# A change to a kernel

A Trainium2 kernel in raw Bass. Each change is traced through the code before it is run; then its result is given, and at the end why.

## The inputs

From the reference program:

~~~python
kernel_name = 'mk_flamingo_gated_d2_seqx_r4_644b22'
~~~

The reference program's inputs, by name, type and shape:

~~~text
x: float32 [8, 256, 256]
ctx_1024: float32 [8, 77, 256]
g_xattn: float32 [2]
g_ffn: float32 [2]
L0_xattn_Wq: float32 [256, 256]
L0_xattn_Wkv: float32 [512, 256]
L0_xattn_Wout: float32 [256, 256]
L0_xattn_bout: float32 [256]
L0_ffn_w1: float32 [8, 256, 704]
L0_ffn_w3: float32 [8, 256, 704]
L0_ffn_w2: float32 [8, 704, 256]
L1_xattn_W_q: float32 [256, 256]
L1_xattn_b_q: float32 [256]
L1_xattn_W_k: float32 [256, 256]
L1_xattn_b_k: float32 [256]
L1_xattn_W_v: float32 [256, 256]
L1_xattn_b_v: float32 [256]
L1_xattn_W_o: float32 [256, 256]
L1_xattn_b_o: float32 [256]
L1_ffn_ln_g: float32 [256]
L1_ffn_ln_b: float32 [256]
L1_ffn_Wr: float32 [256, 7]
L1_ffn_W1: float32 [7, 256, 1024]
L1_ffn_W3: float32 [7, 256, 1024]
L1_ffn_W2: float32 [7, 1024, 256]
L1_ffn_W1s: float32 [256, 1024]
L1_ffn_W3s: float32 [256, 1024]
L1_ffn_W2s: float32 [1024, 256]
~~~

## The kernel

This version passes the check below. Parts that the changes do not touch are left out, as marked.

~~~python
from contextlib import ExitStack
import numpy as np
import concourse.bass as bass
from concourse import mybir
ALU = mybir.AluOpType
ACT = mybir.ActivationFunctionType
F32 = mybir.dt.float32
F32R = mybir.dt.float32r
I32 = mybir.dt.int32
AX_X = mybir.AxisListType.X
P = 128
B, S, D = 8, 256, 256
KT = D // P
HALVES = S // P
T = B * HALVES
# ... lines 16 to 21 left out
C0 = S // E0
M0 = 6
# ... lines 24 to 31 left out
def flamingo_program(nc, x, ctx_t, attn_w, rows, cols, gates, router_w, w_first, w_second, xe, ye, v_d, out):
    with ExitStack() as scope:
# ... lines 34 to 38 left out
        def sb(name, shape, dt=F32):
            size = int(np.prod(shape[1:])) * 4
            t = nc.alloc_sbuf_tensor_at(name, shape, dt, offset=place[0])
            place[0] += size + (-size) % 64
            return t
        xs = sb("residual", [P, T, D])
        act_hi = sb("act_hi", [P, KT, B * S], F32R)
        act_lo = sb("act_lo", [P, KT, B * S], F32R)
# ... lines 47 to 49 left out
        yh = sb("yh", [P, B, HALVES * D])
        ident = sb("ident", [P, P])
        before = sb("before", [P, P])
        ones = sb("ones", [P, P])
        head_mask = sb("head_mask", [P, HT])
        neg_half = sb("neg_half", [P, HALVES])
        eps_tile = sb("eps", [P, HALVES])
        row = sb("row", [P, 5, D])
        bias_cols = sb("bias_cols", [P, 2, 2, KT])
        gate = sb("gate", [P, 4])
# ... lines 60 to 65 stand in the diff
        xn = sb("xn", [P, HALVES, D])
        xn_t = sb("xn_t", [P, KT, S])
        ctx_all = sb("ctx_all", [P, KT, B * KV])
        kb = sb("kb", [P, 2, KT, SC])
        v_rows = sb("v_rows", [P, 2, D])
        v_blk = sb("v_blk", [P, KT * PT, P])
        prob = [sb(f"prob{u}", [P, PT * P]) for u in range(4)]
        prob_t = sb("prob_t", [P, KT * PT, S])
        first_hidden_end = phase + 3 * PIECE * 4 + (FT + M0) * CAP * 4
        assert place[0] <= first_hidden_end
# ... lines 76 to 85 left out
        stage = sb("stage", [P, KT, S])
        o_t = sb("o_t", [P, KT, S])
# ... lines 88 to 101 left out
        q_t = sb("q_t", [P, KT, S])
# ... lines 103 to 117 left out
        first = sb("first", [P, 2 * T])
# ... lines 119 to 128 left out
        def yg(k, t):
            if k == 1:
                return yh_rows[:, t * D:(t + 1) * D]
            n = B * S // 2 // D
            half = (act_hi, act_lo)[t // (KT * n)]
            return half[:, t // n % KT, t % n * D:(t % n + 1) * D].bitcast(F32)
        bank = [psum(f"bank{i}", [P, 512]) for i in range(2)]
        score = [psum(f"score{i}", [P, 1024]) for i in range(2)]
        bank_p = [psum(f"bank_p{i}", [P, 512]) for i in range(2)]
        banks = [bank[0][:], bank[1][:], score[0][:, 0:512], score[0][:, 512:], score[1][:, 0:512], score[1][:, 512:],
# ... lines 139 to 144 left out
        consts, masked, zeros, v_zero, tanh_done = sem("consts"), sem("masked"), sem("zeros"), sem("v_zero"), sem("tanh_done")
# ... lines 146 to 148 left out
        stats2_done, mv2_done, eps2_done, rstd2_done, xn2_ready, xn2t_psum, stage_ready, hi_ready, lo_ready = (
            sem(n) for n in ("stats2_done", "mv2_done", "eps2_done", "rstd2_done", "xn2_ready", "xn2t_psum",
                             "stage_ready", "hi_ready", "lo_ready"))
# ... lines 152 to 154 left out
        k_psum, kt_ready, kb_ready, q_psum, qt_ready = (sem(n) for n in ("k_psum", "kt_ready", "kb_ready", "q_psum", "qt_ready"))
# ... lines 156 to 159 left out
        x_ffn, xb_done = sem("x_ffn"), sem("xb_done")
        hi13, lo13, hi2, lo2, lo2_first = sem("hi13"), sem("lo13"), sem("hi2"), sem("lo2"), sem("lo2_first")
        gu_psum, silu_done, gu_free, hid_hi_done, hid_ready, tail_zero = (
            sem(n) for n in ("gu_psum", "silu_done", "gu_free", "hid_hi_done", "hid_ready", "tail_zero"))
        y0_psum, y0_done = sem("y0_psum"), sem("y0_done")
        ys_psum, ys_done = sem("ys_psum"), sem("ys_done")
        xe_load, xet_psum, xe_hi_done, xe_ready = sem("xe_load"), sem("xet_psum"), sem("xe_hi_done"), sem("xe_ready")
        yr_psum, yr_copied, y_stored = sem("yr_psum"), sem("yr_copied"), sem("y_stored")
        choice, route, e_done, pos_psum, slots_ready = sem("choice"), sem("route"), sem("e_done"), sem("pos_psum"), sem("slots_ready")
# ... lines 169 to 174 stand in the diff
        GU_SHARED = M0 * E0
        GU_ROUTED = GU_SHARED + FT * EARLY
        GU_LATE = GU_ROUTED + 2 * FT * E1
        STREAM = E1 + 2
        assert SLOTS * D % (P * B) == 0 and SLOTS * D // P // B <= B * HALVES * D
        def mm3(o, a_hi, a_lo, b_hi, b_lo, start, stop):
            nc.tensor.matmul(o, a_hi, b_hi, start=start, stop=False)
            nc.tensor.matmul(o, a_hi, b_lo, start=False, stop=False)
            return nc.tensor.matmul(o, a_lo, b_hi, start=False, stop=stop)
# ... lines 184 to 193 left out
        def _(sp):
# ... lines 195 to 214 left out
            def first_pieces(layer, b):
                if layer == 0:
                    zero_slots(b)
                    if isinstance(b, int) and b == 0:
                        for m in range(M0 + 3):
                            sp.dma_start(raw[:, m, :], w_first[0, m]).then_inc(raw_in[m], 16)
            def attention_loads(layer):
# ... lines 222 to 225 left out
                if layer == 0:
                    sp.wait_ge(k_psum, 1)
# ... lines 228 to 230 left out
                sp.wait_ge(v_zero, layer + 1)
# ... lines 232 to 243 left out
            sp.dma_start(gate[:], gates).then_inc(small_in, 16)
# ... lines 245 to 254 left out
            def gate_up_load(e, m):
                sp.wait_ge(lo13, M0 * (e - 1) + m + 1)
                sp.dma_start(raw[:, m, :], w_first[e, m]).then_inc(raw_in[m], 16)
            def down_load(e, j):
# ... lines 259 to 262 left out
                sp.dma_start(raw[:, M0 + j, :], w_first[e, M0 + j]).then_inc(raw_in[M0 + j], 16)
            for m in range(M0):
                gate_up_load(1, m)
            with sp.Fori(0, E0 - 2) as e:
                for m in range(M0):
# ... lines 268 to 272 left out
            for m in range(M0):
                sp.wait_ge(lo13, M0 * (E0 - 1) + m + 1)
# ... lines 275 to 280 left out
            for f in range(M0, FT):
# ... lines 282 to 326 left out
        def _(pe):
            def transpose4(o, src):
                for kt in range(KT):
                    for h in range(HALVES):
                        last = nc.tensor.transpose(o[:, kt * S + h * P:kt * S + (h + 1) * P],
                                                   src[:, h, kt * P:(kt + 1) * P], ident[:])
                return last
            def keys(layer):
                pe.wait_ge(wk_in, 16 * (layer + 1))
                pe.wait_ge(ctx_all_in, 16)
                for dt in range(KT):
                    for hf in range(2):
                        w = B * KV // 2
                        for kt in range(KT):
                            last = nc.tensor.matmul(score[dt][:, hf * 512:hf * 512 + w], wa[:, kt, K, dt * P:(dt + 1) * P],
                                                    ctx_all[:, kt, hf * w:(hf + 1) * w], start=kt == 0, stop=kt == KT - 1)
                last.then_inc(k_psum, 1)
            def norm_t(g):
                pe.wait_ge(xn_ready, g + 1)
                transpose4(bank[0], xn).then_inc(xnt_psum, 1)
            def norm2_t(g):
# ... lines 348 to 354 stand in the diff
                                                start=kt == 0, stop=kt == KT - 1)
                last.then_inc(logit_psum, 1)
            def scores(g, b, u, first):
                dt, qt = divmod(u, 2)
                if not (first and u < 2):
                    pe.wait_ge(sub_done, 4 * g + u - 1)
                for c in range(0, SC, 512):
                    w = min(512, SC - c)
                    last = nc.tensor.matmul(score[u % 2][:, c:c + w], q_t[:, dt, qt * P:(qt + 1) * P],
# ... lines 364 to 373 left out
            def weighted_values(g, dt):
                pe.wait_ge(pt_ready, 8 * g + 4 * dt + 4)
                pe.wait_ge(v_in[dt], 16 * HT * (g + 1))
                for j in range(PT):
                    last = nc.tensor.matmul(bank[1][:, dt * S:(dt + 1) * S], v_blk[:, dt * PT + j, :],
                                            prob_t[:, dt * PT + j, :], start=j == 0, stop=j == PT - 1)
                last.then_inc(pv_psum, 1)
            def project_out(g):
                pe.wait_ge(ot_ready, g + 1)
                for qt in range(HALVES):
                    for dt in range(KT):
                        last = nc.tensor.matmul(bank[1][:, qt * D:(qt + 1) * D], o_t[:, dt, qt * P:(qt + 1) * P],
                                                wa[:, dt, O, :], start=dt == 0, stop=dt == KT - 1)
                last.then_inc(o_psum, 1)
            def queries(g):
                pe.wait_ge(xnt_ready, g + 1)
                for dt in range(KT):
                    for kt in range(KT):
                        last = nc.tensor.matmul(bank[1][:, dt * S:(dt + 1) * S], wa[:, kt, Q, dt * P:(dt + 1) * P],
                                                xn_t[:, kt, :], start=kt == 0, stop=kt == KT - 1)
                last.then_inc(q_psum, 1)
            def values(g):
                pe.wait_ge(ctx_in, 16 * (g + 1))
                for kt in range(KT):
                    last = nc.tensor.matmul(bank[0][0:KV, 0:D], ctx_b[:, kt, :], wa[:, kt, V, :], start=kt == 0, stop=kt == KT - 1)
                last.then_inc(v_psum, 1)
            def attention_step(layer, b, n):
                g = b + B * layer
                start = layer == 0 and n == 0
                settled = n is None or n >= 2
# ... lines 404 to 412 left out
                if settled:
                    pe.wait_ge(v_ready, g + 1)
                    norm2_t(g - 2)
                scores(g, b, 2, start)
                if n != 0:
                    weighted_values(g - 1, 1)
                prob_transposes(g, 0)
                if layer == 1 and settled:
                    route_logits(g - 2, b - 2)
                scores(g, b, 3, start)
                if n != B - 1:
# ... lines 424 to 430 stand in the diff
                if n != 0:
                    project_out(g - 1)
                prob_transposes(g, 1)
                if n != B - 1:
                    if n != 0:
                        pe.wait_ge(x_new, g)
                    queries(g + 1)
                    values(g + 1)
            def attention(layer):
# ... lines 440 to 442 left out
                pe.wait_ge(wa_in, 16 * 3 * (layer + 1))
                queries(B * layer)
                values(B * layer)
                attention_step(layer, 0, 0)
                attention_step(layer, 1, 1)
                with pe.Fori(2, B - 1) as b:
                    attention_step(layer, b, None)
                attention_step(layer, B - 1, B - 1)
                g = B * layer + B - 1
# ... lines 452 to 458 stand in the diff
                prob_transposes(g, 3)
                if layer == 1:
                    route_logits(g - 1, B - 2)
                weighted_values(g, 1)
                project_out(g)
                if layer == 0:
                    keys(1)
                else:
                    shared_weights(0)
                    pe.wait_ge(lo_ready, B + PIECE // S)
# ... lines 469 to 475 stand in the diff
                if layer == 1:
                    shared_gate_up(0, 3)
                    route_logits(g, B - 1)
            def first_layer(e):
                for m in range(M0):
# ... lines 481 to 489 stand in the diff
                    last.then_inc(gu_psum, 1)
                pe.wait_ge(y0_done, e + 1)
                for k in range(M0):
                    j, c = k // 2, k % 2 * D
                    pe.wait_ge(hid_ready, M0 * e + k + 1)
                    if k % 2 == 0:
                        pe.wait_ge(hi2, 3 * e + j + 1)
                        if j == 0:
                            pe.wait_ge(lo2, e + 1)
                        else:
                            pe.wait_ge(lo2_first, 2 * e + j)
                    for h in range(HALVES):
                        last = mm3(bank_p[h][:, 0:D], hid_hi[:, k, h * P:(h + 1) * P], hid_lo[:, k, h * P:(h + 1) * P],
                                   w_hi[:, M0 + j, c:c + D], w_lo[:, M0 + j, c:c + D], k == 0, k == M0 - 1)
                last.then_inc(y0_psum, 1)
            def gate_up(n, f, width, rhs_hi, rhs_lo):
                for gu in range(2):
                    for kt in range(KT):
                        c = kt * 2 * P + gu * P
                        last = mm3(banks[2 + 2 * (f % 2) + gu][:, 0:width], w_hi[:, f, c:c + P], w_lo[:, f, c:c + P],
                                   rhs_hi[kt], rhs_lo[kt], kt == 0, kt == KT - 1)
# ... lines 511 to 521 left out
            def shared_gate_up(c, f):
                n = shared_base(c) + f
                pe.wait_ge(gu_free, n + 2)
                gate_up(n, f, PIECE, *([a[:, kt, c * PIECE:(c + 1) * PIECE] for kt in range(KT)] for a in (act_hi, act_lo)))
# ... lines 526 to 541 left out
            def slots_t(e, hf):
                pe.wait_ge(xe_load, 16 * (e + 1))
                for kt in range(KT):
                    n = 4 * e + KT * hf + kt
                    if not isinstance(e, int) or n >= KT:
                        pe.wait_ge(xe_ready, n - KT + 1)
                    for j in range(3):
                        last = nc.tensor.transpose(bank[kt][:, j * TR:(j + 1) * TR],
                                                   xe_in[:, 3 * hf + j, kt * P:(kt + 1) * P], ident[0:TR, 0:TR])
                    last.then_inc(xet_psum, 1)
            def expert(e, last_one):
                for hf in range(2):
                    pe.wait_ge(xe_ready, 4 * e + KT * hf + KT)
                    for f in range(FT):
# ... lines 556 to 560 left out
                        gate_up(n, f, HC, *([a[:, kt, hf * HC:(hf + 1) * HC] for kt in range(KT)] for a in (xe_hi, xe_lo)))
                        if hf == 1 and f == FT // 2 and not last_one:
                            slots_t(e + 1, 0)
                if not last_one:
                    slots_t(e + 1, 1)
                pe.wait_ge(hi2, 3 * E0 + 4 * (e + 1) + 4)
                pe.wait_ge(lo2, E0 + 4 * (e + 1) + 4)
                for j in range(TT):
                    pe.wait_ge(hid_ready, GU_ROUTED + 2 * FT * e + FT * (j // 3) + FT)
                    if not (isinstance(e, int) and e == 0 and j < 2):
                        pe.wait_ge(yr_copied, TT * e + j - 1)
                    down(bank_p[j % 2][0:TR, 0:D], j * TR, TR).then_inc(yr_psum, 1)
            pe.wait_ge(masked, 2)
            attention(0)
            pe.wait_ge(lo_ready, B)
            pe.wait_ge(hi_ready, B)
            with pe.Fori(0, E0) as e:
                first_layer(e)
            attention(1)
            for f in range(4, FT):
                shared_gate_up(0, f)
            pe.wait_ge(route, 1)
            pick_v = pick[:].rearrange("p c t e -> p (c t e)")
            nc.tensor.matmul(bank[0][:, 0:2 * T * E1], before[:], pick_v, start=True, stop=False)
            nc.tensor.matmul(bank[0][:, 0:2 * T * E1], ones[:], cum[1][:].rearrange("p g e -> p (g e)"),
                             start=False, stop=True).then_inc(pos_psum, 1)
            shared_down_weights(0)
            for j in range(4):
                shared_down(0, j)
            pe.wait_ge(lo_ready, 2 * B)
            pe.wait_ge(hi_ready, 2 * B)
# ... lines 592 to 604 left out
        def _(act):
            def split13(slot_f, n_load, at, width=PIECE):
                act.wait_ge(raw_in[slot_f], 16 * n_load)
                nc.scalar.activation(w_hi[:, at, 0:width], raw[:, slot_f, 0:width], ACT.Copy).then_inc(hi13, 1)
            def split2(slot_j, n_load, at):
                act.wait_ge(raw_in[slot_j], 16 * n_load)
                nc.scalar.activation(w_hi[:, at, :], raw[:, slot_j, :], ACT.Copy).then_inc(hi2, 1)
            def keys(layer):
                act.wait_ge(k_psum, layer + 1)
                w = B * KV // 2
                for dt in range(KT):
                    last = nc.scalar.activation(k_t[:, dt, :].rearrange("p (h n) -> p h n", h=2), score[dt][:].rearrange("p (h n) -> p h n", h=2)[:, :, 0:w], ACT.Identity,
                                                bias=bias_cols[:, layer, 1, dt:dt + 1])
                last.then_inc(kt_ready, 1)
            def norm_t(g):
                act.wait_ge(xnt_psum, g + 1)
                nc.scalar.activation(xn_t[:].rearrange("p k s -> p (k s)"), bank[0][:], ACT.Copy).then_inc(xnt_ready, 1)
            def norm2_t(g, first):
                act.wait_ge(xn2t_psum, g + 1)
                if not first:
# ... lines 625 to 632 stand in the diff
                for dt in range(KT):
                    last = nc.scalar.activation(q_t[:, dt, :], bank[1][:, dt * S:(dt + 1) * S], ACT.Identity,
                                                bias=bias_cols[:, layer, 0, dt:dt + 1])
                last.then_inc(qt_ready, 1)
            def exps(g, u):
                act.wait_ge(sub_done, 4 * g + u + 1)
                pv = prob[u][:, 0:SC]
                nc.scalar.activation(pv, pv, ACT.Exp).then_inc(exp_done, 1)
            def probs_t(g, u):
                dt, qt = divmod(u, 2)
                for grp, (j, n) in enumerate(((0, 3), (3, 2))):
                    act.wait_ge(pt_psum, 8 * g + 2 * u + grp + 1)
                    at = dt * PT + j
                    nc.scalar.activation(prob_t[:, at:at + n, qt * P:(qt + 1) * P],
                                         bank_p[grp][:, 0:n * P].rearrange("p (j n) -> p j n", j=n), ACT.Copy).then_inc(pt_ready, 1)
            def out_t(g):
                act.wait_ge(pv_psum, KT * g + KT)
                nc.scalar.activation(o_t[:].rearrange("p k s -> p (k s)"), bank[1][:], ACT.Copy).then_inc(ot_ready, 1)
            def attention_step(layer, b, n):
                g = b + B * layer
                settled = n is None or n >= 2
                exps(g, 0)
                if n != 0:
                    probs_t(g - 1, 2)
                    probs_t(g - 1, 3)
                if layer == 1 and settled:
                    keep_rows(b - 2, g - 2)
                if settled:
# ... lines 661 to 667 stand in the diff
                probs_t(g, 0)
                if layer == 1 and n in (0, 1):
                    split13(M0 + n, piece13_slot_load(0, M0 + n), M0 + n)
                if layer == 0 and settled:
                    p = bass.ds(b - 2, 1)
                    nc.scalar.activation(w_hi[:, p, :], raw[:, p, :], ACT.Copy).then_inc(hi13, 1)
# ... lines 674 to 679 stand in the diff
                elif layer == 1:
                    for j in range(4):
                        split2(j, piece2_slot_load(0, j), FT + j)
            def keep_rows(b, g):
                act.wait_ge(xn2_ready, g + 1)
# ... lines 685 to 690 stand in the diff
                queries(layer, B * layer)
                if layer == 1:
                    act.wait_ge(y0_psum, E0)
                attention_step(layer, 0, 0)
                attention_step(layer, 1, 1)
                if layer == 0:
                    for m in range(M0):
                        act.wait_ge(raw_in[m], 16)
                    attention_step(layer, 2, 2)
                with act.Fori(3 if layer == 0 else 2, B - 1) as b:
                    attention_step(layer, b, None)
                attention_step(layer, B - 1, B - 1)
                g = B * layer + B - 1
                probs_t(g, 2)
                if layer == 1:
# ... lines 706 to 722 stand in the diff
                nc.scalar.activation(silu[0:rows_n, buf, 0:width], src, ACT.Silu).then_inc(silu_done, 1)
# ... lines 724 to 730 stand in the diff
                act.wait_ge(y0_psum, e + 1)
                for h in range(HALVES):
                    for j in range(B // HALVES):
                        last = nc.scalar.activation(
                            yh[i * C0:(i + 1) * C0, h * (B // HALVES) + j, bass.ds(part * D, D)], bank_p[h][j * C0:(j + 1) * C0, 0:D], ACT.Copy)
                last.then_inc(y0_done, 1)
            def shared_silu(c, f):
                base = GU_SHARED + FT * c if c < EARLY else GU_LATE + FT * (c - EARLY)
                silu_of(base + f, f % 2, banks[2 + 2 * (f % 2)], P, PIECE)
# ... lines 740 to 746 left out
            def expert(e, last_one):
                for hf in range(2):
                    for f in range(FT):
                        silu_of(GU_ROUTED + 2 * FT * e + FT * hf + f, f % 2, banks[2 + 2 * (f % 2)][:, 0:HC], P, HC)
                        if hf == 0 and f < 4:
                            split2(f, piece2_slot_load(e + 1, f), FT + f)
                        if hf == 1:
                            split13(f, piece13_slot_load(e + 2, f), f)
                        if hf == 1 and f == FT // 2 and not last_one:
                            slots_hi(e + 1, 0)
                if not last_one:
                    slots_hi(e + 1, 1)
            def slots_hi(e, hf):
# ... lines 760 to 765 stand in the diff
            act.wait_ge(zero_out, 16 * B)
            per = E0 // HALVES
            with act.Fori(0, HALVES) as part:
                for i in range(per):
                    first_layer(per * part + i, i, part)
            attention(1)
            for f in range(3, FT):
                shared_silu(0, f)
            act.wait_ge(e_done, 1)
            nc.scalar.activation(e_dif[:], e_dif[:], ACT.Exp).then_inc(e_done, 1)
# ... lines 776 to 784 left out
        def _(dve):
# ... lines 786 to 788 left out
            def row_stats(src, st, st_sem, m, m_sem, g):
                for h in range(HALVES):
                    last = nc.vector.bn_stats(st[:, h, :], src(h))
# ... lines 792 to 799 left out
            def norm_stats(layer, b, first):
# ... lines 801 to 805 left out
                if not first:
# ... lines 807 to 809 left out
            def normalise(src, dst, m, r, r_sem, done, g):
                dve.wait_ge(r_sem, g + 1)
                for h in range(HALVES):
                    last = nc.vector.tensor_scalar(dst[:, h, :], src(h), m[:, h, 0:1], r[:, h:h + 1], ALU.subtract, ALU.mult)
                last.then_inc(done, 1)
            def norm(layer, b, first):
                g = b + B * layer
                if not first:
                    dve.wait_ge(xnt_psum, g)
                normalise(lambda h: xs_row(b, h), xn, mv, rstd, rstd_done, xn_ready, g)
            def norm2(layer, b, g, first):
                if not first:
                    dve.wait_ge(xn2t_psum, g)
# ... lines 823 to 825 left out
            def norm3(b, g):
                dve.wait_ge(mv3_done, b + 1)
                for h in range(HALVES):
                    last = nc.vector.scalar_tensor_tensor(out=xn2[:, h, :], in0=xn2[:, h, :], scalar=mv3[:, h, 0:1], in1=row[:, 3, :],
                                                          op0=ALU.subtract, op1=ALU.mult)
                last.then_inc(h_step, 1)
                dve.wait_ge(rstd3_done, b + 1)
                dve.wait_ge(h_step, b + 1)
                for h in range(HALVES):
                    last = nc.vector.scalar_tensor_tensor(out=xn2[:, h, :], in0=xn2[:, h, :], scalar=rstd3[:, h:h + 1], in1=row[:, 4, :],
                                                          op0=ALU.mult, op1=ALU.add)
                last.then_inc(xn2_ready, 1)
# ... lines 838 to 843 left out
            def max_sub(g, u, start):
# ... lines 845 to 849 left out
                nc.vector.tensor_tensor(by_row(prob[u]), by_row(score[u % 2]), mx[:, u].unsqueeze(1).to_broadcast([P, KV, HT]),
                                        ALU.subtract).then_inc(sub_done, 1)
# ... lines 852 to 856 left out
            def values(layer, b, n):
# ... lines 858 to 862 left out
                ins = (nc.vector.tensor_tensor(o, bank[0][0:KV, 0:D], row[0:KV, 2, :], ALU.add) if layer == 1
                       else nc.vector.tensor_copy(o, bank[0][0:KV, 0:D]))
                ins.then_inc(v_ready, 1)
            def add_attention(layer, b, g):
# ... lines 867 to 869 left out
                nc.vector.scalar_tensor_tensor(out=two, in0=bank[1][:], scalar=tanh_gate[:, layer:layer + 1], in1=two,
                                               op0=ALU.mult, op1=ALU.add).then_inc(x_new, 1)
            def norm2_stats(b, g, first):
                dve.wait_ge(x_new, g + 1)
                if not first:
# ... lines 875 to 879 left out
                carry(b)
                row_stats(lambda h: xn2[:, h, :], stats3, stats3_done, mv3, mv3_done, b)
            def keep_logits(b):
                dve.wait_ge(logit_psum, b + 1)
                nc.vector.tensor_copy(logits[:, bass.ds(b * HALVES, HALVES), :],
                                      bank[0][:, 0:HALVES * 8].rearrange("p (h e) -> p h e", h=HALVES)).then_inc(logit_done, 1)
            def attention_step(layer, b, n):
                g = b + B * layer
                start = layer == 0 and n == 0
# ... lines 889 to 894 stand in the diff
                    norm_stats(layer, b + 1, False)
                sums(g, 0)
                max_sub(g, 1, start)
                if more:
                    norm(layer, b + 1, False)
                max_sub(g, 2, start)
                sums(g, 1)
                if layer == 1 and settled:
                    keep_logits(b - 2)
                sums(g, 2)
                max_sub(g, 3, start)
                if n != 0:
                    add_attention(layer, b - 1, g - 1)
                    norm2_stats(b - 1, g - 1, layer == 0 and n == 1)
                sums(g, 3)
                if n != 0:
                    norm2(layer, b - 1, g - 1, layer == 0 and n == 1)
                    if layer == 1:
# ... lines 913 to 919 stand in the diff
                    nc.vector.memset(p[:, SC:], 0.0)
                nc.vector.memset(v_blk[:], 0.0).then_inc(v_zero, 1)
# ... lines 922 to 932 stand in the diff
                with dve.Fori(2, B - 1) as b:
                    attention_step(layer, b, None)
                attention_step(layer, B - 1, B - 1)
                g = B * layer + B - 1
                if layer == 1:
                    keep_logits(B - 2)
# ... lines 939 to 945 stand in the diff
                    for f in range(1, 4):
                        shared_hidden(0, f)
                    keep_logits(B - 1)
            def hidden(n, buf, up, rows_n, at, f, width):
                dve.wait_ge(silu_done, n + 1)
                dve.wait_ge(hid_ready, n) if not isinstance(n, int) or n > 0 else None
                nc.vector.tensor_tensor(prod[0:rows_n, 0:width], silu[0:rows_n, buf, 0:width], up, ALU.mult).then_inc(gu_free, 1)
                dve.wait_ge(gu_free, n + 4)
                nc.vector.tensor_copy(hid_hi[0:rows_n, f, at:at + width], prod[0:rows_n, 0:width]).then_inc(hid_hi_done, 1)
                dve.wait_ge(hid_hi_done, n + 1)
                nc.vector.tensor_tensor(hid_lo[0:rows_n, f, at:at + width], prod[0:rows_n, 0:width],
                                        hid_hi[0:rows_n, f, at:at + width].bitcast(F32), ALU.subtract).then_inc(hid_ready, 1)
# ... lines 958 to 965 stand in the diff
                        nc.vector.tensor_tensor(w_lo[:, M0 + j, :], raw[:, M0 + j, :], w_hi[:, M0 + j, :].bitcast(F32),
                                                ALU.subtract).then_inc(lo2_first, 1)
            def shared_hidden(c, f):
                n = (GU_SHARED + FT * c if c < EARLY else GU_LATE + FT * (c - EARLY)) + f
                hidden(n, f % 2, banks[2 + 2 * (f % 2) + 1], P, 0, f, PIECE)
            def shared_add(c, j):
                dve.wait_ge(ys_psum, 4 * c + j + 1)
                two = xs[:, 4 * c + j, :]
                nc.vector.scalar_tensor_tensor(out=two, in0=bank_p[j % 2][:, 0:D], scalar=tanh_gate[:, 3:4], in1=two,
# ... lines 975 to 980 left out
            def slots_lo(e, hf):
                for kt in range(KT):
                    dve.wait_ge(xe_hi_done, 4 * e + KT * hf + kt + 1)
                    nc.vector.tensor_tensor(xe_lo[:, kt, hf * HC:(hf + 1) * HC], bank[kt][:, 0:HC],
                                            xe_hi[:, kt, hf * HC:(hf + 1) * HC].bitcast(F32), ALU.subtract).then_inc(xe_ready, 1)
            def expert(e, last_one):
                for hf in range(2):
                    for f in range(FT):
                        hidden(GU_ROUTED + 2 * FT * e + FT * hf + f, f % 2, banks[2 + 2 * (f % 2) + 1][:, 0:HC], P, hf * HC, f, HC)
# ... lines 990 to 998 left out
            def routing_choices():
# ... lines 1000 to 1008 left out
                for c in range(2):
                    src = lv if c == 0 else cand[:]
                    step(nc.vector.tensor_reduce(top[:, c, :], src, AX_X, ALU.max))
                    step(nc.vector.tensor_tensor(eq[:], src, top[:, c, :].unsqueeze(2).to_broadcast(wide), ALU.is_equal))
# ... lines 1013 to 1017 left out
                nc.vector.tensor_tensor(e_dif[:], top[:, 1, :], top[:, 0, :], ALU.subtract).then_inc(e_done, 1)
# ... lines 1019 to 1032 left out
            def routing_slots(steps):
# ... lines 1034 to 1039 left out
                step(nc.vector.tensor_tensor(cum[0][:], bank[0][:, 0:2 * T * E1].rearrange("p (g e) -> p g e", e=E1), flat, ALU.mult))
                step(nc.vector.tensor_reduce(pos[:], cum[0][:], AX_X, ALU.add))
                step(nc.vector.tensor_tensor(cum[0][:], flat, base_e[:].unsqueeze(1).to_broadcast([P, 2 * T, E1]), ALU.mult))
                step(nc.vector.tensor_reduce(first[:], cum[0][:], AX_X, ALU.add))
                step(nc.vector.tensor_scalar(keep[:], pos[:], float(CAP), None, ALU.is_lt))
                step(nc.vector.tensor_tensor(slot[:], pos[:], first[:], ALU.add))
# ... lines 1046 to 1048 left out
                dve.wait_ge(e_done, 2)
                step(nc.vector.tensor_scalar(den[:], e_dif[:], 1.0, None, ALU.add))
                step(nc.vector.reciprocal(gates12[:, 0, :], den[:]))
                step(nc.vector.tensor_tensor(gates12[:, 1, :], gates12[:, 0, :], e_dif[:], ALU.mult))
                nc.vector.scalar_tensor_tensor(out=weight[:], in0=gates12[:].rearrange("p c t -> p (c t)"), scalar=tanh_gate[:, 3:4],
                                               in1=keep[:], op0=ALU.mult, op1=ALU.mult).then_inc(slots_ready, 1)
            clear_attention()
            dve.wait_ge(v_zero, 1)
            dve.wait_ge(tanh_done, 1)
            for layer in range(2):
# ... lines 1059 to 1066 stand in the diff
            dve.sem_inc(gu_free, 3)
            dve.sem_inc(y0_done, 1)
            with dve.Fori(0, E0) as e:
                first_layer(e)
            attention(1)
            routing_choices()
            for f in range(4, FT):
                shared_hidden(0, f)
            steps = [0]
            routing_slots(steps)
# ... lines 1077 to 1107 left out
        def _(pool):
# ... lines 1109 to 1132 left out
            def act_low(b, g):
                pool.wait_ge(hi_ready, g + 1)
                settle(pool)
                nc.gpsimd.tensor_tensor(act_lo[:, :, bass.ds(b * S, S)], stage[:], act_hi[:, :, bass.ds(b * S, S)].bitcast(F32),
                                        ALU.subtract).then_inc(lo_ready, 1)
            def low(slot_f, at):
                return nc.gpsimd.tensor_tensor(w_lo[:, at, :], raw[:, slot_f, :], w_hi[:, at, :].bitcast(F32), ALU.subtract)
            def attention_step(layer, b, n):
                g = b + B * layer
                settled = n is None or n >= 2
# ... lines 1143 to 1150 left out
                if settled:
                    act_low(b - 2, g - 2)
                normalise_probs(g, 2)
                if layer == 1 and n in (0, 1):
                    low13(PIECES0 + M0 + n, M0 + n, M0 + n)
                if layer == 0 and settled:
# ... lines 1157 to 1159 left out
                    nc.gpsimd.tensor_tensor(w_lo[:, p, :].rearrange("p a n -> p (a n)"), raw[:, p, :].rearrange("p a n -> p (a n)"),
                                            w_hi[:, p, :].rearrange("p a n -> p (a n)").bitcast(F32), ALU.subtract).then_inc(lo13, 1)
# ... lines 1162 to 1166 left out
            def attention(layer):
                rstd_of(mv, rstd, eps_done, rstd_done, B * layer, mv_done)
                add_out_bias(layer, 0)
                pool.wait_ge(kt_ready, layer + 1)
# ... lines 1171 to 1174 left out
                    attention_step(layer, b, None)
                attention_step(layer, B - 1, B - 1)
                g = B * layer + B - 1
                act_low(B - 2, g - 1)
                if layer == 1:
                    for j in range(2):
                        low2(3 * E0 + j, j, FT + j)
                rstd_of(mv2, rstd2, eps2_done, rstd2_done, g, mv2_done)
                if layer == 1:
# ... lines 1184 to 1190 stand in the diff
            def low2(n, slot_j, at):
                pool.wait_ge(hi2, n + 1)
                low(slot_j, at).then_inc(lo2, 1)
            def first_layer(e):
                pool.wait_ge(hi2, 3 * e + 1)
                low(M0, M0).then_inc(lo2, 1)
                for m in range(M0):
                    low13(M0 * (e + 1) + m, m, m)
            def expert(e):
# ... lines 1200 to 1250 left out
def kernel(**inputs):
    import concourse.bacc as bacc
    from concourse.bass_utils import run_bass_kernel_spmd
    a = {k: np.asarray(v) for k, v in inputs.items()}
    f32 = np.float32
    def pad(t, rows):
        return np.concatenate([t, np.zeros((rows - t.shape[0],) + t.shape[1:], f32)]) if t.shape[0] < rows else t
    def attention_weights(*w):
        return np.stack([m.T for m in w], 1).reshape(KT, P, 4, D)
    def gate_up_pieces(w1, w3, n):
        g, u = (w[:, :n * P].reshape(KT, P, n, P) for w in (w1, w3))
        return [np.stack([g[:, :, f], u[:, :, f]], 2).transpose(1, 0, 2, 3).reshape(P, PIECE) for f in range(n)]
    def down_pieces(w2, n):
        w = pad(w2, n * 2 * P).reshape(n, 2, P, D)
        return [w[j].transpose(1, 0, 2).reshape(P, PIECE) for j in range(n)]
    first = []
# ... lines 1267 to 1273 stand in the diff
    zero = np.zeros(D, f32)
    wkv = a["L0_xattn_Wkv"]
    def on_rows(*v):
        return np.broadcast_to(np.stack(v), (P, len(v), v[0].shape[0]))
    def columns(v):
        return v.reshape(KT, P).T
    arrays = {
        "x_d": a["x"].reshape(T, P, D).transpose(1, 0, 2),
        "ctx_d": a["ctx_1024"].reshape(B * KV, D).T.reshape(KT, P, B, KV),
        "attn_w_d": np.stack([attention_weights(a["L0_xattn_Wq"], wkv[:D], wkv[D:], a["L0_xattn_Wout"]),
                              attention_weights(a["L1_xattn_W_q"], a["L1_xattn_W_k"], a["L1_xattn_W_v"], a["L1_xattn_W_o"])]),
        "rows_d": on_rows(a["L0_xattn_bout"], a["L1_xattn_b_o"], a["L1_xattn_b_v"], a["L1_ffn_ln_g"], a["L1_ffn_ln_b"]),
        "cols_d": np.stack([np.stack([columns(zero), columns(zero)], 1),
                            np.stack([columns(a["L1_xattn_b_q"]), columns(a["L1_xattn_b_k"])], 1)], 1),
        "gates_d": np.broadcast_to(np.concatenate([a["g_xattn"], a["g_ffn"]]), (P, 4)),
        "router_d": np.concatenate([a["L1_ffn_Wr"], np.zeros((D, 1), f32)], 1).reshape(KT, P, 8).transpose(1, 0, 2),
        "w_first_d": np.stack(first),
        "w_second_d": np.stack(second),
    }
    arrays = {k: np.ascontiguousarray(v) for k, v in arrays.items()}
# ... lines 1294 to 1301 left out
    return np.asarray(r.results[0]["out_d"]).transpose(1, 0, 2).reshape(B, S, D)
~~~

## The check

Each version is built for the chip and then run in the instruction-level simulator with its race detector on. The run must end, and the outputs must be finite and agree with the reference within bounds. A version can fail by a data race, a semaphore race, a deadlock, NaN or inf, wrong values, a read of memory that it has not written, or a refusal by the build. The simulator fills memory that was never written with NaN and refuses most reads of bytes that still belong to an earlier tile. The race detector takes semaphore waits and drains, with what follows from them, as order. Queue order serves between TensorE's matmuls and transposes, except in the row-tile case below; on another engine it does not order a compute instruction's write after an earlier compute instruction's read, whatever the distance. It also counts as data races, when nothing orders them, two engines on one PSUM bank and 32-partition quadrant, reads included; two matmuls from different row tiles of one tiling mode into one bank and quadrant; and two Pool instructions in which different Q7 cores both read or both write the same 16 partitions, the cores being counted from each operand's start partition. A wait on an engine's compute instruction covers its earlier compute instructions. Most reads of SBUF or PSUM bytes last written under another tensor's name are refused, padding included.

## Change 1, to the kernel above

~~~diff
--- before.py
+++ after.py
@@ -60,6 +60,7 @@
         tanh_gate = sb("tanh_gate", [P, 4])
         rw = sb("rw", [P, KT, 8])
         logits = sb("logits", [P, T, 8])
+        warm = sb("warm", [P, 1])
         order_w = sb("order_w", [P, E1])
         base_e = sb("base_e", [P, E1])
         phase = place[0]
@@ -169,6 +170,8 @@
         scattered, rows_kept = sem("scattered"), sem("rows_kept")
         gathered = [sem(f"gathered{i}") for i in range(4)]
         added, final, stored = sem("added"), sem("final"), sem("stored")
+        def staged(layer, g):
+            return g + 1 - layer
         PIECES0 = M0 * E0
         SHARED_CHUNKS = B * S // PIECE
         EARLY = SHARED_CHUNKS // 2
@@ -348,7 +351,7 @@
                 pe.wait_ge(xn2_ready, g + 1)
                 transpose4(bank[0], xn2).then_inc(xn2t_psum, 1)
             def route_logits(g, b):
-                pe.wait_ge(stage_ready, g + 1)
+                pe.wait_ge(stage_ready, staged(1, g))
                 for h in range(HALVES):
                     for kt in range(KT):
                         last = nc.tensor.matmul(bank[0][:, h * 8:h * 8 + 8], stage[:, kt, h * P:(h + 1) * P], rw[:, kt, :],
@@ -424,7 +427,7 @@
                     if not settled:
                         pe.wait_ge(v_ready, g + 1)
                     else:
-                        pe.wait_ge(stage_ready, g - 1)
+                        pe.wait_ge(stage_ready, staged(layer, g - 2))
                         if layer == 1:
                             pe.wait_ge(logit_done, b - 1)
                     norm_t(g + 1)
@@ -452,7 +455,7 @@
                 pe.wait_ge(x_new, g)
                 weighted_values(g, 0)
                 prob_transposes(g, 2)
-                pe.wait_ge(stage_ready, g - 1)
+                pe.wait_ge(stage_ready, staged(layer, g - 2))
                 if layer == 1:
                     pe.wait_ge(logit_done, B - 2)
                 norm2_t(g - 1)
@@ -469,7 +472,7 @@
                     pe.wait_ge(hi_ready, B + PIECE // S)
                     for f in range(3):
                         shared_gate_up(0, f)
-                pe.wait_ge(stage_ready, g)
+                pe.wait_ge(stage_ready, staged(layer, g - 1))
                 if layer == 1:
                     pe.wait_ge(logit_done, B - 1)
                 norm2_t(g)
@@ -481,9 +484,9 @@
                     pe.wait_ge(hi13, M0 * e + m + 1)
                     pe.wait_ge(lo13, M0 * e + m + 1)
                     pe.wait_ge(gu_free, M0 * e + m + 1)
-                    for gu in range(2 if m < M0 - 1 else 1):
+                    for gu in range(1 if m == 0 else 2):
                         for kt in range(KT):
-                            c = kt * (2 * P if m < M0 - 1 else P) + gu * P
+                            c = kt * (P if m == 0 else 2 * P) + gu * P
                             rhs = [a[:, kt, :].rearrange("p (b s) -> p b s", s=S)[:, :, bass.ds(e * C0, C0)] for a in (act_hi, act_lo)]
                             last = mm3(banks[2 + m % 3][:, gu * S:(gu + 1) * S], w_hi[:, m, c:c + P], w_lo[:, m, c:c + P],
                                        rhs[0], rhs[1], kt == 0, kt == KT - 1)
@@ -625,8 +628,8 @@
                     act.wait_ge(lo_ready, g)
                     act.wait_ge(hi_ready, g)
                 nc.scalar.activation(stage[:].rearrange("p k s -> p (k s)"), bank[0][:], ACT.Copy).then_inc(stage_ready, 1)
-            def high(g, b):
-                act.wait_ge(stage_ready, g + 1)
+            def high(layer, g, b):
+                act.wait_ge(stage_ready, staged(layer, g))
                 nc.scalar.activation(act_hi[:, :, bass.ds(b * S, S)], stage[:], ACT.Copy).then_inc(hi_ready, 1)
             def queries(layer, g):
                 act.wait_ge(q_psum, g + 1)
@@ -661,7 +664,7 @@
                     norm2_t(g - 2, layer == 0 and n == 2)
                 exps(g, 1)
                 if settled:
-                    high(g - 2, b - 2)
+                    high(layer, g - 2, b - 2)
                 exps(g, 2)
                 if n != 0:
                     out_t(g - 1)
@@ -674,6 +677,8 @@
                 if n != B - 1:
                     norm_t(g + 1)
                 exps(g, 3)
+                if n == B - 1:
+                    warm_up(ACT.Silu)
                 probs_t(g, 1)
                 if n != B - 1:
                     queries(layer, g + 1)
@@ -685,6 +690,7 @@
                 nc.scalar.activation(yh[:, bass.ds(b, 1), :].rearrange("p a n -> p (a n)"),
                                      xn2[:].rearrange("p h d -> p (h d)"), ACT.Copy).then_inc(rows_kept, 1)
             def attention(layer):
+                warm_up(ACT.Exp)
                 if layer == 0:
                     keys(0)
                 norm_t(B * layer)
@@ -706,17 +712,19 @@
                     keep_rows(B - 2, g - 1)
                 norm2_t(g - 1, False)
                 probs_t(g, 3)
-                high(g - 1, B - 2)
+                high(layer, g - 1, B - 2)
                 out_t(g)
                 if layer == 0:
+                    act.wait_ge(xn2t_psum, B)
+                    nc.scalar.activation(act_hi[:, :, (B - 1) * S:], bank[0][:].rearrange("p (k s) -> p k s", k=KT), ACT.Copy).then_inc(hi_ready, 1)
                     act.wait_ge(kb_ready, B)
                     keys(1)
                 else:
                     for f in range(3):
                         shared_silu(0, f)
                     keep_rows(B - 1, g)
-                norm2_t(g, False)
-                high(g, B - 1)
+                    norm2_t(g, False)
+                    high(layer, g, B - 1)
             def silu_of(n, buf, src, rows_n, width):
                 act.wait_ge(gu_psum, n + 1)
                 act.wait_ge(gu_free, n + 2)
@@ -724,7 +732,7 @@
             def first_layer(e, i, part):
                 for m in range(M0):
                     src = banks[2 + m % 3]
-                    silu_of(M0 * e + m, m % 2, src[:, 0:S] if m < M0 - 1 else src[0:64, 0:S], P if m < M0 - 1 else 64, S)
+                    silu_of(M0 * e + m, m % 2, src[0:64, 0:S] if m == 0 else src[:, 0:S], 64 if m == 0 else P, S)
                     if m < 3:
                         split2(M0 + m, e + 1, M0 + m)
                     split13(m, e + 2, m)
@@ -760,6 +768,8 @@
                 for kt in range(KT):
                     act.wait_ge(xet_psum, 4 * e + KT * hf + kt + 1)
                     nc.scalar.activation(xe_hi[:, kt, hf * HC:(hf + 1) * HC], bank[kt][:, 0:HC], ACT.Copy).then_inc(xe_hi_done, 1)
+            def warm_up(function):
+                nc.scalar.activation(warm[:], gate[:, 0:1], function)
             act.wait_ge(small_in, 64)
             nc.scalar.activation(tanh_gate[:], gate[:], ACT.Tanh).then_inc(tanh_done, 1)
             attention(0)
@@ -889,6 +899,8 @@
                 settled = n is None or n >= 2
                 more = n != B - 1
                 max_sub(g, 0, start)
+                if layer == 1 and settled:
+                    norm3(b - 2, g - 2)
                 if more:
                     if layer == 1:
                         add_first_layer(b + 1)
@@ -913,7 +925,7 @@
                         norm3_stats(b - 1)
                 if more:
                     values(layer, b + 1, None if n is None else n + 1)
-                if layer == 1 and n != 0:
+                if layer == 1 and n == B - 1:
                     norm3(b - 1, g - 1)
             def clear_attention():
                 for p in prob:
@@ -922,11 +934,12 @@
             def attention(layer):
                 if layer == 1:
                     dve.wait_ge(y0_done, E0 + 1)
-                    clear_attention()
-                    dve.wait_ge(v_zero, 2)
                     add_first_layer(0)
                 norm_stats(layer, 0, layer == 0)
                 norm(layer, 0, layer == 0)
+                if layer == 1:
+                    clear_attention()
+                    dve.wait_ge(v_zero, 2)
                 values(layer, 0, 0)
                 attention_step(layer, 0, 0)
                 attention_step(layer, 1, 1)
@@ -939,7 +952,11 @@
                 add_attention(layer, B - 1, g)
                 norm2_stats(B - 1, g, False)
                 norm2(layer, B - 1, g, False)
-                if layer == 1:
+                if layer == 0:
+                    dve.wait_ge(hi_ready, B)
+                    nc.vector.tensor_tensor(act_lo[:, :, (B - 1) * S:], bank[0][:].rearrange("p (k s) -> p k s", k=KT),
+                                            act_hi[:, :, (B - 1) * S:].bitcast(F32), ALU.subtract).then_inc(lo_ready, 1)
+                else:
                     norm3_stats(B - 1)
                     shared_hidden(0, 0)
                     norm3(B - 1, g)
@@ -958,8 +975,8 @@
             def first_layer(e):
                 for m in range(M0):
                     src = banks[2 + m % 3]
-                    up = src[:, S:2 * S] if m < M0 - 1 else src[64:P, 0:S]
-                    hidden(M0 * e + m, m % 2, up, P if m < M0 - 1 else 64, 0, m, S)
+                    up = src[64:P, 0:S] if m == 0 else src[:, S:2 * S]
+                    hidden(M0 * e + m, m % 2, up, 64 if m == 0 else P, 0, m, S)
                     if 2 <= m <= 3:
                         j = m - 1
                         dve.wait_ge(hi2, 3 * e + j + 1)
@@ -1059,8 +1076,9 @@
                 last = nc.vector.tensor_scalar(row[:, layer, :], row[:, layer, :], tanh_gate[:, layer:layer + 1], None, ALU.mult)
             last.then_inc(bias_done, 1)
             attention(0)
+            dve.wait_ge(k_psum, 2)
             for t in (hid_hi, hid_lo):
-                last = nc.vector.memset(t[64:P, M0 - 1, 0:S].bitcast(F32), 0.0)
+                last = nc.vector.memset(t[64:P, 0, 0:S].bitcast(F32), 0.0)
             last.then_inc(tail_zero, 1)
             dve.wait_ge(tail_zero, 1)
             dve.wait_ge(zero_out, 16 * B)
@@ -1184,7 +1202,7 @@
                     rstd_of(mv3, rstd3, eps3_done, rstd3_done, B - 1, mv3_done)
                     for j in range(2, 4):
                         low2(3 * E0 + j, j, FT + j)
-                act_low(B - 1, g)
+                    act_low(B - 1, g)
             def low13(n, slot_f, at):
                 pool.wait_ge(hi13, n + 1)
                 low(slot_f, at).then_inc(lo13, 1)
@@ -1267,7 +1285,8 @@
     for w1, w3, w2 in zip(a["L0_ffn_w1"], a["L0_ffn_w3"], a["L0_ffn_w2"]):
         tail = np.concatenate([w1[:, 5 * P:], w3[:, 5 * P:]], 1).reshape(KT, P, P).transpose(1, 0, 2).reshape(P, KT * P)
         tail = np.concatenate([tail, np.zeros_like(tail)], 1)
-        first.append(np.stack(gate_up_pieces(w1, w3, 5) + [tail] + down_pieces(w2, 3)))
+        w2 = np.concatenate([pad(w2[5 * P:], P), w2[:5 * P]])
+        first.append(np.stack([tail] + gate_up_pieces(w1, w3, 5) + down_pieces(w2, 3)))
     second = [np.stack(gate_up_pieces(w1, w3, FT) + down_pieces(w2, FT // 2))
               for w1, w3, w2 in [(a["L1_ffn_W1s"], a["L1_ffn_W3s"], a["L1_ffn_W2s"])]
               + list(zip(a["L1_ffn_W1"], a["L1_ffn_W3"], a["L1_ffn_W2"]))]
~~~

### Trace

1. Hunks in order.
 - New SBUF tensor `warm` [P,1], before `phase`.
 - `staged(layer, g)` returns g + 1 - layer.
 - PE waits on `stage_ready` go through `staged` in `route_logits`, the attention step and the tail.
 - PE `first_layer`: the half-width piece moves from m = 5 to m = 0 (`banks[2 + m % 3]`, `w_hi`, `w_lo`).
 - ACT `high` takes the layer.
 - ACT `warm_up` writes `warm` from `gate`.
 - ACT layer 0 tail: `stage` is skipped for g = 7, `act_hi` is written straight from `bank[0]`, and this comes before `keys(1)`.
 - ACT and DVE `first_layer`: half piece at m = 0.
 - DVE: `norm3` moves one step later.
 - DVE: `clear_attention` moves behind the first norm of layer 1.
 - DVE layer 0 tail: writes `act_lo` from `bank[0]` and increments `lo_ready`.
 - DVE: wait on `k_psum` 2, and the zeroed tail chunk moves from 5 to 0.
 - Pool: `act_low(B - 1, g)` only in layer 1.
 - Host: tail piece and its w2 rows come first.

2. `stage_ready`. Layer 0 now makes 7 stage copies (g = 0..6). Layer 1's g = 8 makes the eighth: `staged(1, 8)` = 8. Its last, g = 15, gives 15 = `staged(1, 15)`. PE at the end of layer 0 waits `staged(0, 6)` = 7 before `norm2_t(7)` overwrites `bank[0]`, which is the copy for g = 6. At b = 7 of layer 0, `staged(0, 5)` = 6. The counts agree.

3. Host weights. The width is 5·128 + 64 columns: the tail piece has 64 gate and 64 up columns per kt, stored at c = kt·128. PE at m = 0 uses `c = kt * P`, one gu, into columns 0:256. Gate is on partitions 0-63 and up on 64-127, matching `src[0:64, 0:S]` and `src[64:P, 0:S]`. `pad(w2[5 * P:], P)` yields 128 rows for k = 0, followed by 640 rows for k = 1..5. The product's order matches.

4. Zero rows. Hidden chunk 0, partitions 64:128, is multiplied at k = 0 by zero rows of w2 but must be finite. DVE memsets `t[64:P, 0, 0:S]` once. `hidden` at m = 0 writes only 0:64, so the zeros last for all experts, and PE's wait on `hid_ready` follows that DVE work. The offsets of `hid_hi` and `hid_lo` are left out. The new `dve.wait_ge(k_psum, 2)` orders the memset after PE's last read of `ctx_all`. `prob` and `v_blk` were last read before `project_out(7)`, whose result DVE has already consumed. Nothing in the printed lines speaks against the memset.

5. `act_hi` and `act_lo` for b = 7. ACT waits `xn2t_psum` 8, reads `bank[0]` and increments `hi_ready` to 8. DVE waits `hi_ready` 8, so the two reads of that bank do not overlap. VectorE has one PSUM input and one SBUF input, and the Trainium skill's page "PSUM — Partial Sum Buffer" allows one PSUM tensor input per VectorE instruction. Both operands are legal.

6. `lo_ready` now has increments from Pool (7) and DVE (1). Could a wait be met by the wrong one? ACT's `norm2_t(6)` waits `lo_ready` 6 before it can lead to `hi_ready` 8, so DVE's increment comes after the sixth. The order of increments 7 and 8 does not matter here. The printed waits from there ask for 8, which takes both. This closes.

7. ACT order in the layer 0 tail. Before: `keys(1)`, then `norm2_t(7)`, then `high(7)`. Now: copy to `act_hi` with `hi_ready` 8, then `act.wait_ge(kb_ready, B)`, then `keys(1)`, which reads `score[dt][:]` for dt = 0, 1 and increments `kt_ready`. Formerly PE's wait on `hi_ready` 8 covered ACT's `keys(1)`, being earlier in the ACT queue. Is that read still ordered before the next PE write into the score banks?

8. PE after `norm2_t(7)`: `pe.wait_ge(lo_ready, B)`, `pe.wait_ge(hi_ready, B)`, then `first_layer(0)`. At m = 0 it waits `hi13` 1, `lo13` 1, `gu_free` 1, then writes `banks[2]`, which is `score[0][:, 0:512]`, columns 0:256. ACT's `keys(1)` reads columns 0:w of both halves of `score[0]`: the same bank, all quadrants, overlapping columns.

9. The waits, one at a time.
 - `hi_ready` 8: signalled by the ACT instruction in front of `keys(1)`, so it does not cover `keys(1)`.
 - `lo_ready` 8: DVE after `hi_ready` 8, and Pool's `act_low(6)`; neither waits for `keys(1)`.
 - `hi13` 1: ACT's split of piece 0 in step b = 2 of layer 0, long before.
 - `lo13` 1: Pool's low part of the same piece, from the same stretch.
 - `gu_free` 1: `dve.sem_inc(gu_free, 3)`, behind `k_psum` 2 (PE's production of the keys, not ACT's read), `tail_zero` 1 and `zero_out` 16·B.

10. `zero_out` comes from `zero_slots(b)` in SP's layer 0 pieces; its body is left out. The printed caller is `first_pieces`, working per batch in layer 0, and nothing printed ties it to `kt_ready` 2. The printed Pool wait `pool.wait_ge(kt_ready, layer + 1)` for layer 1 comes in attention(1), after this point. ACT's next dependence on PE is `gu_psum` 1 in `silu_of`, which points the other way. So PE's first `mm3` at m = 0 and ACT's `keys(1)` read of `score[0]` are unordered. m = 1 (`banks[3]`) and m = 2 (`banks[4]`, in `score[1]`) have the same exposure, with `gu_free` already at 3. The PSUM page says that a TensorE write and a ScalarE read in one bank and quadrant at once are a collision.

11. Would timing hide it? DVE's subtraction and two memsets run beside ACT's two key activations, but between these PE and ACT instructions the detector counts order only through waits and drains, with what follows from them. A late gate would not supply the missing edge.

12. `norm3` in layer 1: steps 2..7 handle b = 0..5, the end of step 7 handles 6, and the tail handles 7, so `h_step` keeps its sequence. PE has issued the score that `max_sub(g, 0)` needs before `norm2_t(g - 2)`, so no cycle shows. The Pool position of `rstd3` is left out.

13. `clear_attention` after `norm(1, 0)`: still behind `y0_done` E0 + 1, and `v_zero` 2 is still waited before `values(1, 0, 0)`. SP's value loads wait `v_zero` too. This holds.

14. `warm_up`: `gate` is loaded before `small_in` 64 is waited, nobody reads `warm`, and its one-column output is legal on ScalarE. Closed.

15. Weighing. The indexing, weight reordering, counts and zero rows hold. One fault stands out: moving the `hi_ready` increment ahead of ACT's `keys(1)` removes the only printed edge from that read of `score` to the first feed-forward writes in the same banks. The forecast is a data race on `score[0]` at the start of `first_layer(0)`, before any numeric comparison.

Verdict before the run: it fails with a data race (chance of passing: 9 in 100).

### Result

The version failed with a data race.

~~~text
PsumBankConflict: PSUM bank conflict (core 0): PE WRITE(score0) and the earlier Activation READ(score0) both use PSUM bank 2, partitions 0-31, and nothing orders them: the earlier instruction is Activation instruction #155 and engine PE is only synchronized with Activation instructions through #154.
Prior Instruction I-4298 : ACT Activation wait:S[k_psum]>=2 out=[dt.float32@k_t_82_set:[[1232, 128], [1, 616]]] in=[dt.float32@score0_set:[[1024, 128], [512, 2], [1, 308]], dt.float32@bias_cols_63_set+6:[[8, 128], [1, 1]], 1, 0] func=ActivationFunctionType.Identity 
Current Instruction I-1281 :  PE Matmult out=[dt.float32@score0_set:[[1024, 128], [1, 256]]] in=[dt.float32r@act_hi_50_set:R[PE_tmp_1279][[4096, 128], [256, 8], [1, 32]], dt.float32r@w_hi_53_set:[[6144, 128], [1, 128]]] start_tensor_calc=True stop_tensor_calc=False tile_size=(128, 128) tile_position=(0, 0) 
~~~

## Trying a fix

Steps 7 to 10 found this fault: Activation #155, I-4298, is the `keys(1)` read of `score0`, PE's I-1281 is the first m = 0 matmul, and #154 is where the waits end. PE needs `kt_ready` 2, whose increment follows both key activations, before its expert loop.

~~~diff
--- before.py
+++ after.py
@@ -578,4 +578,5 @@
             pe.wait_ge(lo_ready, B)
             pe.wait_ge(hi_ready, B)
+            pe.wait_ge(kt_ready, 2)
             with pe.Fori(0, E0) as e:
                 first_layer(e)
~~~

The wait covers the reads of `score[0]` and `score[1]`, so all three rotating feed-forward outputs follow them. PE has already issued `keys(1)` and `norm2_t(7)`, so ACT can reach `kt_ready` 2 without anything later from PE. Each layer increments it once, so the count is exact. What could still fail is a fault the first message hid: the moved `norm3` against left-out Pool lines, or the zeroed chunk's overlay. Chance of passing: 80 in 100.

The patched version passed the check.

The pass confirms that `kt_ready` 2 was the missing edge; it was not run on a chip. The patch cures the fault and keeps all of the change, giving up only the overlap of `keys(1)` with the first expert matmuls. Waiting for `kt_ready` 2 on DVE, in place of `dve.wait_ge(k_psum, 2)`, looks like another place, since `dve.sem_inc(gu_free, 3)` follows it. That placement was not run. That ACT gets past `act.wait_ge(kb_ready, B)` without a later PE instruction rests on left-out lines that raise `kb_ready`; the patched run ended, so the wait was met. No hunk was tested alone.

## Why change 1 failed

The check decides the case: two engines on one PSUM bank and quadrant need an order, and a wait on an engine's compute instruction covers, of that engine's compute instructions, only the signalling one and those before it. Before the change, `keys(1)` stood ahead of `high(g, B - 1)`, so `hi_ready` 8 covered its reads. The PSUM page of the Trainium skill says that readers in such a collision mostly get wrong data; whether the two would overlap in time on a chip was not run.

The trace in hindsight. The forecast was right, and for the real cause; steps 7 to 9 decided it. Step 10 could not see the body of `zero_slots`; the message settles that no edge came from there. Step 10's added exposure, `banks[3]` and `banks[4]`, is not named by the message but falls under the same wait. Step 4 leaned on the unprinted placement of `hid_hi` and `hid_lo`, and step 12 on unprinted Pool and PE lines. The patched version keeps both changes, and its pass shows no fault in them in the simulator.

To carry over. When a semaphore increment is moved ahead of another instruction on the same engine, list every buffer that instruction reads or writes. For each one, look for a wait or another order that still stands between that access and a later conflicting one. Two accesses conflict if either is a write; in PSUM, any two engines on one bank and quadrant conflict, reads included.
